# A change to a kernel

A Trainium2 kernel in Tile for eight cores. Each change is traced through the code before it is run; then its result is given, and at the end why.

## The inputs

From the reference program:

~~~python
kernel_name = 'mk_prb_d1_jaxref_r4_65530d'
_drawn_inputs = setup_float32
def setup_float32(seed: int=0):
    np.random.seed(seed)
    _w = jnp.asarray
    def _L0_attn_setup():
        import jax, jax.numpy as jnp
        import numpy as np
        B, S, D_MODEL, N_HEADS = (2, 512, 512, 16)
        HEAD_DIM = D_MODEL // N_HEADS
        ROPE_BASE = 10000.0
        def _rope_cos_sin(seq_len, head_dim, dtype):
            inv_freq = 1.0 / ROPE_BASE ** (jnp.arange(0, head_dim, 2, dtype=jnp.float32) / head_dim)
            t = jnp.arange(seq_len, dtype=jnp.float32)
            freqs = jnp.outer(t, inv_freq)
            emb = jnp.concatenate([freqs, freqs], axis=-1)
            return (jnp.cos(emb).astype(dtype), jnp.sin(emb).astype(dtype))
        def _rotate_half(x):
            half = x.shape[-1] // 2
            return jnp.concatenate([-x[..., half:], x[..., :half]], axis=-1)
        def _apply_rope(q, k):
            cos, sin = _rope_cos_sin(q.shape[2], q.shape[3], q.dtype)
            cos = cos[None, None]
            sin = sin[None, None]
            q = q * cos + _rotate_half(q) * sin
            k = k * cos + _rotate_half(k) * sin
            return (q, k)
        key = jax.random.key(0)
        kx, kq, kk, kv, ko = jax.random.split(key, 5)
        s = 1.0 / np.sqrt(D_MODEL)
        return {'x': jax.random.normal(kx, (B, S, D_MODEL), dtype=jnp.float32), 'Wq': jax.random.normal(kq, (D_MODEL, D_MODEL), dtype=jnp.float32) * s, 'Wk': jax.random.normal(kk, (D_MODEL, D_MODEL), dtype=jnp.float32) * s, 'Wv': jax.random.normal(kv, (D_MODEL, D_MODEL), dtype=jnp.float32) * s, 'Wo': jax.random.normal(ko, (D_MODEL, D_MODEL), dtype=jnp.float32) * s}
    _L0_attn_in = _L0_attn_setup()
    def _L0_ffn_setup():
        import jax, jax.numpy as jnp
        import numpy as np
        NUM_EXPERTS_PER_TOK = 2
        key = jax.random.key(0)
        k1, k2, k3, k4 = jax.random.split(key, 4)
        B, S, D, O, E = (4, 512, 512, 512, 8)
        x = jax.random.normal(k1, (B, S, D), dtype=jnp.float32)
        gate_w = jax.random.normal(k2, (E, D), dtype=jnp.float32) * (1.0 / np.sqrt(D))
        expert_w = jax.random.normal(k3, (E, O, D), dtype=jnp.float32) * (1.0 / np.sqrt(D))
        expert_b = jax.random.normal(k4, (E, O), dtype=jnp.float32) * 0.01
        return {'x': x, 'gate_w': gate_w, 'expert_w': expert_w, 'expert_b': expert_b}
    _L0_ffn_in = _L0_ffn_setup()
    _d = {'L0_attn_x': _L0_attn_in['x'], 'L0_attn_Wq': _L0_attn_in['Wq'], 'L0_attn_Wk': _L0_attn_in['Wk'], 'L0_attn_Wv': _L0_attn_in['Wv'], 'L0_attn_Wo': _L0_attn_in['Wo'], 'L0_ffn_gate_w': _L0_ffn_in['gate_w'], 'L0_ffn_expert_w': _L0_ffn_in['expert_w'], 'L0_ffn_expert_b': _L0_ffn_in['expert_b']}
    _x0 = _d['L0_attn_x']
    _d['L0_attn_x'] = jax.random.normal(jax.random.fold_in(jax.random.key(0), 1), (8, 512, 512), dtype=_x0.dtype)
    del _x0
    return _d
def setup_float32(seed=0):
    import zlib
    import numpy as np
    out = dict(_drawn_inputs(seed))
    spreads = {}
    factors = {'L0_ffn_expert_b': 8.0}
    for name, (base, spread) in spreads.items():
        noise = np.random.default_rng([zlib.crc32(name.encode()), seed]).standard_normal(out[name].shape)
        drawn = base * np.exp(spread * noise) if base else spread * noise
        out[name] = jnp.asarray(drawn.astype(out[name].dtype))
    for name, factor in factors.items():
        out[name] = (out[name] * factor).astype(out[name].dtype)
    return out
def setup_inputs():
    return {k: jnp.asarray(v).astype(jnp.bfloat16) for k, v in setup_float32(0).items()}
~~~

## The kernel

This version passes the check below.

~~~python
import numpy as np
from concourse import bass, mybir
from concourse.libnrt import (
    PhysicalAddress,
    get_dma_mask_from_physical,
    logical_to_physical_core_id,
)
DT = mybir.dt
BF = DT.bfloat16
FH = DT.float16
F32 = DT.float32
I32 = DT.int32
U16 = DT.uint16
AF = mybir.ActivationFunctionType
ALU = mybir.AluOpType
ET = mybir.EngineType
AX = mybir.AxisListType
S, D, H, HD, E = 512, 512, 16, 32, 8
C = 64
NT = S // 128
def input_shard_spec():
    return {"L0_attn_x": (("core_a", "core_b", "hbm"), None, None)}
def _rope_tables():
    import ml_dtypes
    inv = 1.0 / 10000.0 ** (np.arange(0, HD, 2, dtype=np.float32) / HD)
    fr = np.outer(np.arange(S, dtype=np.float32), inv)
    emb = np.concatenate([fr, fr], axis=-1).T
    sign = np.where(np.arange(HD) < HD // 2, -1.0, 1.0)[:, None]
    t = np.concatenate([np.tile(np.cos(emb), (4, 1)), np.tile(sign * np.sin(emb), (4, 1))], axis=1)
    return t.astype(ml_dtypes.bfloat16)
def _mats():
    import ml_dtypes
    before = np.triu(np.ones((128, 128), np.float32), 1)
    ones = np.ones((128, 128), np.float32)
    return np.concatenate([before, ones], axis=1).astype(ml_dtypes.bfloat16)
def _consts():
    import ml_dtypes
    io8 = np.tile(np.arange(E, dtype=np.float32), (128, 1))
    io64 = np.tile(np.arange(1, C + 1, dtype=np.float32), (128, 1))
    t = np.concatenate([_rope_tables().astype(np.float32), io8, io64], axis=1)
    return t.astype(ml_dtypes.bfloat16)
def _off():
    t = np.arange(E)[None, :] * 2 * C + np.arange(NT)[:, None] // 2 * C - 1
    return np.tile(t.reshape(1, NT * E), (128, 1)).astype(np.float32)
def _sel():
    import ml_dtypes
    return np.repeat(np.eye(E, dtype=np.float32), 128, axis=1).astype(ml_dtypes.bfloat16)
def kernel(tc, ins, outs):
    nc = tc.nc
    x_d = ins["L0_attn_x"]
    out = outs[0]
    v, sc, g, pe = nc.vector, nc.scalar, nc.gpsimd, nc.tensor
    d_mats = nc.inline_tensor(_mats())
    d_cst = nc.inline_tensor(_consts())
    d_sel = nc.inline_tensor(_sel())
    d_off = nc.inline_tensor(_off())
    keys_np = np.concatenate([np.tile(np.arange(S), (128, 1)), np.arange(128)[:, None] + 128 * np.arange(NT)[None, :]], axis=1)
    d_keys = nc.inline_tensor(keys_np.astype(np.float32))
    scale = 1.0 / float(np.sqrt(np.float32(HD)))
    with (
        tc.sbuf_pool(name="sb", bufs=1) as sb,
        tc.sbuf_pool(name="dn", bufs=1) as dn,
        tc.sbuf_pool(name="wk", bufs=2) as wk,
        tc.sbuf_pool(name="pTp", bufs=5) as pTp,
        tc.sbuf_pool(name="sw", bufs=1) as sw,
        tc.sbuf_pool(name="rq", bufs=8) as rq,
        tc.sbuf_pool(name="rp", bufs=8) as rp,
        tc.psum_pool(name="pss", bufs=2) as pss,
        tc.psum_pool(name="psv", bufs=1) as psv,
        tc.psum_pool(name="pso", bufs=3) as pso,
    ):
        every = sb.tile([128, E, NT, D], BF, name="every")
        x = sb.tile([128, NT, D], BF, name="x")
        xr = x_d[0].rearrange("(t p) d -> p t d", p=128)
        mats = sb.tile([128, 256], BF, name="mats")
        cst = sb.tile([128, 2 * S + E + C], BF, name="cst")
        sel = sb.tile([8, E, 128], BF, name="sel")
        gw = sb.tile([8, D], BF, name="gw")
        eb = sb.tile([40, D], BF, name="eb")
        wT = {}
        xT = dn.tile([128, 4, S], BF, name="xT", tag="0")
        def load(k, src):
            tag = {"Wq": "1", "Wk": "2", "Wv": "3"}.get(k)
            wT[k] = (dn if tag else sb).tile([128, 4, 512], BF, name="w" + str(k), tag=tag or "w" + str(k))
            nc.sync.dma_start_transpose(out=wT[k][:], in_=src)
        sc.preload_act_table_set("natural_log_exp_and_others")
        nc.sync.dma_start(out=x[:, 0:1], in_=xr[:, 0:1])
        nc.scalar.dma_start(out=x[:, 1:2], in_=xr[:, 1:2])
        nc.sync.dma_start(out=x[:, 2:3], in_=xr[:, 2:3])
        nc.scalar.dma_start(out=x[:, 3:4], in_=xr[:, 3:4])
        nc.scalar.dma_start(out=mats[:], in_=d_mats[:, :])
        load("Wq", ins["L0_attn_Wq"][:, :])
        load("Wk", ins["L0_attn_Wk"][:, :])
        nc.sync.dma_start(out=cst[:], in_=d_cst[:, :])
        nc.sync.dma_start(out=gw[:], in_=ins["L0_ffn_gate_w"][:, :])
        nc.sync.dma_start_transpose(out=xT[:], in_=x_d[0])
        load("Wv", ins["L0_attn_Wv"][:, :])
        off = sb.tile([128, NT, E], F32, name="off")
        nc.sync.dma_start(out=off[:].rearrange("p h e -> p (h e)"), in_=d_off[:, :])
        rows_d = tc.dram_tile([E * 2 * C, D], BF, name="rows_d")
        zero = sb.tile([128, 512], BF, name="zero")
        v.memset(zero[:].bitcast(F32), 0.0)
        nc.sync.dma_start(
            out=rows_d[:, :].rearrange("(p r) d -> p r d", r=8), in_=zero[:, None, :].to_broadcast([128, 8, D])
        )
        for h in range(2):
            nc.sync.dma_start(out=eb[32 * h : 32 * h + 8, :], in_=ins["L0_ffn_expert_b"][:, :])
        nc.sync.dma_start(out=sel[:].rearrange("p e m -> p (e m)"), in_=d_sel[:, :])
        for e in range(E):
            load(e, ins["L0_ffn_expert_w"][e])
        cos, sin = cst[:, 0:512], cst[:, 512:1024]
        io8 = cst[:, 2 * S : 2 * S + E]
        io64 = cst[:, 2 * S + E :]
        before, ones = (mats[:, 128 * k : 128 * k + 128] for k in range(2))
        warm = zero
        pw = pso.tile([128, S], F32, name="pw", tag="o")
        for k in range(8):
            pe.matmul(pw[:], lhsT=warm[:, 0:128], rhs=warm[:], start=True, stop=True)
        ident = sb.tile([128, 128], BF, name="ident")
        idn = ident[:]
        g.memset(idn, 1.0)
        g.affine_select(
            out=idn, in_=idn, pattern=[[-1, 128]], compare_op=ALU.is_equal, fill=0.0, base=0, channel_multiplier=1
        )
        tri = sb.tile([128, 128], BF, name="tri")
        g.memset(tri[:], 1.0)
        g.affine_select(
            out=tri[:], in_=tri[:], pattern=[[1, 128]], compare_op=ALU.is_ge, fill=0.0, base=0, channel_multiplier=-1
        )
        eps = sb.tile([128, 1], F32, name="eps")
        v.memset(eps[:], 1e-5)
        onef = sb.tile([128, 128], F32, name="onef")
        g.memset(onef[:], 1.0)
        xnT = sb.tile([128, 4, S], BF, name="xnT")
        xn = sb.tile([128, NT, D], BF, name="xn")
        st = sb.tile([128, NT, 6], F32, name="st")
        mv = sb.tile([128, NT, 2], F32, name="mv")
        rs = sb.tile([128, NT], F32, name="rs")
        nm = sb.tile([128, NT], F32, name="nm")
        def stats(t):
            v.bn_stats(st[:, t, :], x[:, t, :])
            v.bn_aggr(mv[:, t, :], st[:, t, :])
            sc.activation(rs[:, t : t + 1], mv[:, t, 1:2], AF.Ln, bias=eps[:])
            sc.activation(rs[:, t : t + 1], rs[:, t : t + 1], AF.Exp, scale=-0.5)
        def normalise(t):
            v.tensor_scalar(xn[:, t, :], x[:, t, :], mv[:, t, 0:1], rs[:, t : t + 1], op0=ALU.subtract, op1=ALU.mult)
            tp = pso.tile([128, 4, 128], BF, name="tp", tag="o")
            for d in range(4):
                pe.transpose(tp[:, d, :], xn[:, t, d * 128 : d * 128 + 128], idn)
            sc.activation(xnT[:, :, t * 128 : t * 128 + 128], tp[:], AF.Copy)
        gT = sb.tile([128, 4, 8], BF, name="gT")
        shp = [128, NT, E]
        L = sb.tile([128, NT, E], F32, name="L")
        top = sb.tile([128, NT, 8], F32, name="top")
        ti = sb.tile([128, NT, 8], U16, name="ti")
        w12 = sb.tile([128, 2, NT], F32, name="w12")
        e2 = sb.tile([128, NT], F32, name="e2")
        gs = sb.tile([128, E], F32, name="gs")
        wg = sb.tile([128, NT, E], BF, name="wg")
        oh = sb.tile([128, 2, NT, E], F32, name="oh")
        wgT = sb.tile([40, 2, 128], BF, name="wgT")
        wgs = sb.tile([8, S], BF, name="wgs")
        mk = sb.tile([128, NT, E], BF, name="mk")
        slot = sb.tile([128, NT, E], BF, name="slot")
        one = {i: sb.tile([128, E, C], BF, name="one%d" % i) for i in (2, 0)}
        Xs = [sb.tile([128, 4, E, 2 * C], BF, name="Xs%d" % p) for p in range(2)]
        ys = [sb.tile([128, E, D], BF, name="ys%d" % p) for p in range(2)]
        def gate_weights():
            tg = pso.tile([128, 4, 8], BF, name="tg", tag="o")
            for d in range(4):
                pe.transpose(tg[:, d, :], gw[:, d * 128 : d * 128 + 128], idn[0:8, 0:8])
            v.tensor_copy(gT[:], tg[:])
        def gate():
            pl = pso.tile([128, NT + 1, E], F32, name="pl", tag="o")
            for d in range(4):
                pe.matmul(pl[:, NT, :], lhsT=ones, rhs=gT[:, d, :], start=d == 0, stop=d == 3)
            for t in range(NT):
                for d in range(4):
                    pe.matmul(pl[:, t, :], lhsT=xT[:, d, t * 128 : t * 128 + 128], rhs=gT[:, d, :], start=d == 0, stop=d == 3)
            v.tensor_copy(gs[:], pl[:, NT, :])
            v.tensor_tensor(L[:], gs[:, None, :].to_broadcast(shp), nm[:, :, None].to_broadcast(shp), op=ALU.mult)
            v.tensor_tensor(L[:], L[:], pl[:, 0:NT, :], op=ALU.add)
            for t in range(NT):
                v.max(top[:, t, :], L[:, t, :])
            for t in range(NT):
                v.max_index(ti[:, t, :], top[:, t, :], L[:, t, :])
            for k in range(2):
                v.tensor_tensor(oh[:, k], io8[:, None, :].to_broadcast(shp), ti[:, :, k : k + 1].to_broadcast(shp), op=ALU.is_equal)
            v.tensor_tensor(mk[:], oh[:, 0], oh[:, 1], op=ALU.add)
        def place():
            pp = pso.tile([128, NT, E], F32, name="pp", tag="o")
            pe.matmul(pp[:].rearrange("p t e -> p (t e)"), lhsT=before, rhs=mk[:].rearrange("p t e -> p (t e)"), start=True, stop=True)
            v.scalar_tensor_tensor(slot[:], pp[:], 1.0, mk[:], op0=ALU.add, op1=ALU.mult)
        sh = [128, E, C]
        def mark(i):
            v.tensor_tensor(
                one[i][:],
                io64[:, None, :].to_broadcast(sh),
                slot[:, i, :, None].to_broadcast(sh),
                op=ALU.is_equal,
            )
        def differ():
            v.tensor_tensor(e2[:], top[:, :, 1], top[:, :, 0], op=ALU.subtract)
            v.tensor_tensor(e2[:], e2[:], rs[:], op=ALU.mult)
        def weigh():
            sc.activation(e2[:], e2[:], AF.Exp)
            v.tensor_scalar(w12[:, 0], e2[:], 1.0, None, op0=ALU.add)
            v.reciprocal(w12[:, 0], w12[:, 0])
            v.tensor_tensor(w12[:, 1], e2[:], w12[:, 0], op=ALU.mult)
            for k in range(2):
                v.tensor_tensor(oh[:, k], oh[:, k], w12[:, k, :, None].to_broadcast(shp), op=ALU.mult)
            v.tensor_tensor(wg[:], oh[:, 0], oh[:, 1], op=ALU.add)
        def dispatch_two(i, dd, engines):
            p, h = i % 2, i // 2
            pd = pss.tile([128, 2, E, C], F32, name="pd2", tag="s")
            for k in range(2):
                d = 2 * dd + k
                pe.matmul(
                    pd[:, k],
                    lhsT=xn[:, i, d * 128 : d * 128 + 128],
                    rhs=one[i][:],
                    start=True,
                    stop=True,
                )
            for k in range(2):
                (sc.copy if engines[k] == "a" else v.tensor_copy)(Xs[p][:, 2 * dd + k, :, h * C : h * C + C], pd[:, k])
        ad = sb.tile([128, NT, E], F32, name="ad")
        over = sb.tile([128, NT, E], F32, name="over")
        at4 = sb.tile([128, 2, NT, E], F32, name="at4")
        rowf = sb.tile([128, 2, NT], F32, name="rowf")
        row = sb.tile([128, 2, NT], I32, name="row")
        def slot_rows():
            v.tensor_tensor(ad[:], slot[:], off[:], op=ALU.add)
            v.tensor_scalar(over[:], slot[:], float(C), 65536.0, op0=ALU.is_gt, op1=ALU.mult)
        def token_rows():
            v.tensor_tensor(ad[:], ad[:], over[:], op=ALU.add)
            v.tensor_tensor(at4[:], oh[:], ad[:, None, :, :].to_broadcast([128, 2, NT, E]), op=ALU.mult)
            v.reduce_sum(rowf[:], at4[:], axis=AX.X)
            v.tensor_copy(row[:], rowf[:])
        scatters = []
        def scatter(i, k):
            put = g.indirect_dma_start(
                rows_d[:, :],
                bass.IndirectOffsetOnAxis(ap=row[:, k, i : i + 1], axis=0),
                xn[:, i, :],
                None,
                bounds_check=E * 2 * C - 1,
                oob_is_err=False,
            )
            for other in scatters:
                tc.declare_no_dep(put.ins, other, reason="different rows")
            scatters.append(put.ins)
        def gather(k):
            got = nc.sync.dma_start_transpose(
                out=Xs[1][:, :, 4 * k : 4 * k + 4, :].rearrange("p d e c -> p d (e c)"), in_=rows_d[k * 512 : k * 512 + 512, :]
            )
            for put in scatters:
                tc.add_manual_dep(
                    got.ins,
                    put.name,
                    mybir.DependencyInfo(mybir.DependencyClass.Sync, mybir.DependencyReason.DATA),
                    reason="reads the rows",
                )
        ys_d = [tc.dram_tile([E * 2 * C, D], BF, name="ys_d%d" % p) for p in range(2)]
        yt, dg = {}, {}
        def room(p):
            both = dn.tile([128, 2, 2, D], BF, name="yt%d" % p, tag="02"[p])
            g.memset(both[:].rearrange("p i k d -> p (i k d)").bitcast(F32), 0.0)
            for h in range(2):
                yt[p + 2 * h] = both[:, h]
        def diagonals():
            for i in (2, 0, 3, 1):
                for k in range(2):
                    dg[i, k] = sb.tile([128, 128], BF, name="dg%d%d" % (i, k))
                    g.tensor_scalar(dg[i, k][:], idn, w12[:, k, i : i + 1], None, op0=ALU.mult)
        def merge(i, po, cols=slice(0, D)):
            for k in range(2):
                pe.matmul(po[:, cols], lhsT=dg[i, k][:], rhs=yt[i][:, k, cols], start=False, stop=False)
        def store(p, e0, e1):
            nc.sync.dma_start(
                out=ys_d[p][e0 * 2 * C : e1 * 2 * C, :].rearrange("(e s) d -> s e d", s=2 * C), in_=ys[p][:, e0:e1, :]
            )
        def fetch(i, k):
            g.indirect_dma_start(
                yt[i][:, k, :],
                None,
                ys_d[i % 2][:, :],
                bass.IndirectOffsetOnAxis(ap=row[:, k, i : i + 1], axis=0),
                bounds_check=E * 2 * C - 1,
                oob_is_err=False,
            )
        def expert(p, e):
            py = pso.tile([128, D], F32, name="py", tag="o")
            for d in range(4):
                pe.matmul(py[:], lhsT=Xs[p][:, d, e, :], rhs=wT[e][:, d, :], start=d == 0, stop=d == 3)
            if (e % 2 == 0 or e > 4) if p else e in (2, 3, 5, 7):
                sc.activation(ys[p][:, e, :], py[:], AF.Copy)
            else:
                v.tensor_copy(ys[p][:, e, :], py[:])
        def gate_transposed():
            tw = pso.tile([40, 2, 128], BF, name="tw", tag="o")
            for t in range(NT):
                h = t // 2
                pe.transpose(tw[32 * h : 32 * h + 8, t % 2, :], wg[:, t, :], idn, tile_position=(0, 32 * h))
            for h in range(2):
                v.tensor_copy(wgT[32 * h : 32 * h + 8], tw[32 * h : 32 * h + 8])
        def bias(p, po, cols=slice(0, D), start=False):
            for h in range(2):
                rows = slice(32 * h, 32 * h + 8)
                pe.matmul(po[h][:, cols], lhsT=wgT[rows, p, :], rhs=eb[rows, cols], start=start, stop=False, tile_position=(32 * h, 0))
        def bias_even():
            for i in (2, 0):
                pos[i] = pso.tile([128, D], F32, name="po", tag="o")
            bias(0, [pos[0], pos[2]], start=True)
        def safe_gates():
            tw = pso.tile([8, S], BF, name="tws", tag="o")
            for t in range(NT):
                pe.transpose(tw[:, t * 128 : t * 128 + 128], wg[:, t, :], idn)
            v.tensor_copy(wgs[:], tw[:])
        qk = sb.tile([128, 4, 2, S], BF, name="qk")
        t12 = {}
        pqs = {}
        def rotations(z, oo):
            for b in range(2):
                pq = pqs[z, oo]
                qs = rq.tile([128, S], BF, name="qs")
                sc.activation(qs[:], pq[b], AF.Copy)
                g.tensor_tensor(qk[:, 2 * oo + b, z], qs[:], cos, op=ALU.mult)
                t12[z, 2 * oo + b] = qs
        halves = list(range(HD // 2, HD)) + list(range(HD // 2))
        def twist(z, o, engine=v):
            t2 = rp.tile([128, S], BF, name="t2")
            v.stream_shuffle(t2[:], t12[z, o][:], halves)
            engine.tensor_tensor(t2[:], t2[:], sin, op=ALU.mult)
            t12[z, o] = t2
        def q_product():
            for oo in range(2):
                pq = pss.tile([128, 2, S], F32, name="pq", tag="s")
                pqs[0, oo] = [pq[:, 0], pq[:, 1]]
            stats(0)
            stats(1)
            normalise(0)
            for t in range(NT):
                if t + 2 < NT:
                    stats(t + 2)
                if t + 1 < NT:
                    normalise(t + 1)
                ts = slice(t * 128, t * 128 + 128)
                for o in range(4):
                    for d in range(4):
                        pe.matmul(
                            pqs[0, o // 2][o % 2][:, ts],
                            lhsT=wT["Wq"][:, d, o * 128 : o * 128 + 128],
                            rhs=xnT[:, d, ts],
                            start=d == 0,
                            stop=d == 3,
                        )
            v.tensor_scalar(nm[:], mv[:, :, 0], -1.0, None, op0=ALU.mult)
        def k_product(oo):
            if oo:
                pq = pss.tile([128, 2, S], F32, name="pq", tag="s")
                pq = [pq[:, 0], pq[:, 1]]
            else:
                pq = [pso.tile([128, S], F32, name="pq", tag="o")[:] for _ in range(2)]
            for b in range(2):
                for d in range(4):
                    c0 = (2 * oo + b) * 128
                    pe.matmul(pq[b], lhsT=wT["Wk"][:, d, c0 : c0 + 128], rhs=xnT[:, d, :], start=d == 0, stop=d == 3)
            pqs[1, oo] = pq
        def rotate(z, o):
            v.tensor_tensor(qk[:, o, z], qk[:, o, z], t12[z, o][:], op=ALU.add)
        V = sb.tile([128, NT, H, HD + 1], BF, name="V")
        g.memset(V[:, :, :, HD : HD + 1], 1.0)
        def values(t):
            pv = pso.tile([128, D], F32, name="pv", tag="o")
            for d in range(4):
                pe.matmul(pv[:], lhsT=xnT[:, d, t * 128 : t * 128 + 128], rhs=wT["Wv"][:, d, :], start=d == 0, stop=d == 3)
            sc.activation(V[:, t, :, 0:HD], pv[:].rearrange("p (h d) -> p h d", d=HD), AF.Copy)
        mine = sb.tile([128, NT, D], BF, name="mine")
        sums = sb.tile([128, NT, H], F32, name="sums")
        aTs = sb.tile([128, NT, 4, 128], BF, name="aTs")
        ds = bass.ds
        def transposed(i, atf, d0=0, d1=4, engine="dve"):
            tpa = pso.tile([128, 4, 128], BF, name="tpa", tag="o")
            for d in range(d0, d1):
                pe.transpose(tpa[:, d, :], atf[:, d * 128 : d * 128 + 128], idn)
            if engine == "both":
                sc.copy(aTs[:, i, 0:2], tpa[:, 0:2])
                v.tensor_copy(aTs[:, i, 2:4], tpa[:, 2:4])
            else:
                v.tensor_copy(aTs[:, ds(i, 1), d0:d1], tpa[:, None, d0:d1])
        ats, pTs = {}, {}
        def flat(i):
            at, w = ats[i]
            return at[:, w].rearrange("p h d -> p (h d)")
        def scores(units, engine):
            blocks = [(i, q, j) for i, q in units for j in range(i)] + [(i, q, i) for i, q in units]
            n = 128 * len(blocks)
            m = 128 * len(units)
            ps = [pss.tile([128, 2, 512], F32, name="ps", tag="s") for _ in range(2)]
            for c, (i, q, j) in enumerate(blocks):
                for r in range(4):
                    p0 = 32 * r
                    pe.matmul(
                        ps[r // 2][:, r % 2, c * 128 : c * 128 + 128],
                        lhsT=qk[p0 : p0 + 32, q, 1, j * 128 : j * 128 + 128],
                        rhs=qk[p0 : p0 + 32, q, 0, i * 128 : i * 128 + 128],
                        start=True,
                        stop=True,
                        tile_position=(p0, 0),
                    )
            for k in range(2):
                pT = pTp.tile([128, 2, 512], BF, name="pT")
                sc.activation(pT[:, :, 0:n], ps[k][:, :, 0:n], AF.Exp, scale=scale)
                last = pT[:, :, n - m : n].rearrange("p r (b t) -> p r b t", t=128)
                if engine is g:
                    g.affine_select(
                        out=last,
                        in_=last,
                        pattern=[[0, 2], [0, m // 128], [1, 128]],
                        compare_op=ALU.is_ge,
                        fill=0.0,
                        base=0,
                        channel_multiplier=-1,
                    )
                else:
                    v.tensor_tensor(last, last, tri[:, None, None, :].to_broadcast([128, 2, m // 128, 128]), op=ALU.mult)
                for c, (i, q, j) in enumerate(blocks):
                    for r in range(2):
                        pTs[i, j, 4 * q + 2 * k + r] = pT[:, r, c * 128 : c * 128 + 128]
        av = psv.tile([128, 2, 4, HD + 1], F32, name="av")
        at2 = sb.tile([128, 2, H, HD], BF, name="at2")
        def mix(units):
            m = len(units)
            i0, q0 = units[0]
            same = units[-1][0] == i0
            for w, (i, q) in enumerate(units):
                if i not in ats:
                    at = wk.tile([128, 1, H, HD], BF, name="at") if same else at2
                    ats[i] = (at, 0 if same else w)
            for w, (i, q) in enumerate(units):
                for r in range(4):
                    for j in range(i + 1):
                        pe.matmul(
                            av[:, w, r, :],
                            lhsT=pTs[i, j, 4 * q + r],
                            rhs=V[:, j, 4 * q + r, :],
                            start=j == 0,
                            stop=j == i,
                        )
            h = slice(4 * q0, 4 * q0 + 4)
            t0 = {2: 0, 3: 2, 1: 3}[i0]
            if m == 1 or not same:
                at = ats[i0][0][:, 0:m, h, :]
                sm = sums[:, t0 : t0 + m, h, None]
            else:
                at = ats[i0][0][:, 0, 4 * q0 : 4 * q0 + 8, :].rearrange("p (w h) c -> p w h c", w=2)
                sm = sums[:, t0, 4 * q0 : 4 * q0 + 8, None].rearrange("p (w h) c -> p w h c", w=2)
            rc = wk.tile([128, 2, 4, 1], F32, name="rc")
            v.reciprocal(rc[:, 0:m], av[:, 0:m, :, HD : HD + 1])
            v.tensor_tensor(at, av[:, 0:m, :, 0:HD], rc[:, 0:m].to_broadcast([128, m, 4, HD]), op=ALU.mult)
            v.tensor_copy(sm, av[:, 0:m, :, HD : HD + 1])
        at_s = sw.tile([128, H, HD], BF, name="at_s")
        keys = sw.tile([128, S + NT], F32, name="keys")
        def safe_heads(i, o):
            for r in range(4):
                p0 = 32 * r
                h = o * 4 + r
                ps = pss.tile([128, 2, 512], F32, name="ps", tag="s")
                qh = sw.tile([32, 1, 128], BF, name="qh")
                kh = sw.tile([32, 1, S], BF, name="kh")
                sc.activation(qh[:], qk[p0 : p0 + 32, ds(o, 1), 0, ds(i * 128, 128)], AF.Copy)
                sc.activation(kh[:], qk[p0 : p0 + 32, ds(o, 1), 1, :], AF.Copy)
                pe.matmul(ps[:, 0, :], lhsT=qh[:, 0, :], rhs=kh[:, 0, :], start=True, stop=True)
                sf = sw.tile([128, 512], F32, name="sf")
                v.tensor_scalar(sf[:], keys[:, 0:S], keys[:, ds(i + S, 1)], -3.0e38, op0=ALU.is_gt, op1=ALU.mult)
                v.scalar_tensor_tensor(sf[:], ps[:, 0, :], scale, sf[:], op0=ALU.mult, op1=ALU.add)
                mx = sw.tile([128, 1], F32, name="mx")
                v.reduce_max(mx[:], sf[:], axis=AX.X)
                v.tensor_scalar(sf[:], sf[:], mx[:], None, op0=ALU.subtract)
                P = sw.tile([128, 512], BF, name="P")
                sc.activation(P[:], sf[:], AF.Exp)
                tpp = pso.tile([128, 4, 128], BF, name="tpp", tag="o")
                for j in range(NT):
                    pe.transpose(tpp[:, j, :], P[:, j * 128 : j * 128 + 128], idn)
                PT = sw.tile([128, 4, 128], BF, name="PT")
                v.tensor_copy(PT[:], tpp[:])
                av = pso.tile([128, 1, HD + 1], F32, name="avs", tag="o")
                for j in range(NT):
                    pe.matmul(
                        av[:, 0, :],
                        lhsT=PT[:, j, :],
                        rhs=V[:, j, ds(h, 1), :].rearrange("p a c -> p (a c)"),
                        start=j == 0,
                        stop=j == NT - 1,
                    )
                rc = sw.tile([128, 1], F32, name="rcs")
                v.reciprocal(rc[:], av[:, 0, HD : HD + 1])
                v.tensor_scalar(at_s[:, ds(h, 1), :], av[:, :, 0:HD], rc[:], None, op0=ALU.mult)
        pos = {}
        def dense(i):
            po = pso.tile([128, D], F32, name="po", tag="o")
            for e in range(E):
                pb = pso.tile([128, 128], F32, name="pb", tag="o")
                pe.matmul(pb[:], lhsT=sel[:, e, :], rhs=wgs[:, ds(i * 128, 128)], start=True, stop=True)
                wb = sw.tile([128, 128], BF, name="wb")
                sc.activation(wb[:], pb[:], AF.Copy)
                xe = sw.tile([128, 4, 128], BF, name="xe")
                v.tensor_tensor(xe[:], xnT[:, :, ds(i * 128, 128)], wb[:, None, :].to_broadcast([128, 4, 128]), op=ALU.mult)
                for d in range(4):
                    pe.matmul(po[:], lhsT=xe[:, d, :], rhs=wT[e][:, d, :], start=e == 0 and d == 0, stop=False)
            return po
        def outgoing(i, c0, c1, po, added):
            dst = mine[:, ds(i, 1), c0:c1]
            if added == "act":
                sc.activation(dst, po[:, None, c0:c1], AF.Copy)
            elif added:
                v.tensor_copy(dst, po[:, None, c0:c1])
            else:
                v.tensor_tensor(dst, po[:, None, c0:c1], x[:, ds(i, 1), c0:c1], op=ALU.add)
        def wo(i, po, cols=slice(0, D)):
            for d in range(4):
                lhsT = aTs[:, ds(i, 1), d, :].rearrange("p a t -> p (a t)")
                pe.matmul(po[:, cols], lhsT=lhsT, rhs=wT["Wo"][:, d, cols], start=False, stop=d == 3)
        def complete(i, po=None):
            slow = po is not None
            if slow:
                pe.matmul(po[:], lhsT=wgs[:, ds(i * 128, 128)], rhs=eb[0:8, :], start=False, stop=False)
            else:
                po = pos[i]
            if not slow:
                merge(i, po)
            wo(i, po)
            for c in range(0, D, 256):
                outgoing(i, c, c + 256, po, False)
        pieces = [(2, 0, 256), (2, 256, 512), (0, 0, 512), (3, 0, 256), (3, 256, 512), (1, 0, 256), (1, 256, 512)]
        def send_pieces(ks):
            for arm in tc.SwitchCoreId([ET.Pool, ET.SP], n=128):
                r = arm.logical % 8
                base = arm.logical - r
                phys = [logical_to_physical_core_id(base + q, arm.node_id_4) for q in range(8)]
                if r == 0 and 0 in ks:
                    cc.wait_entry_barrier(synchronizes=[every[:]])
                for k in ks:
                    i, c0, c1 = pieces[k]
                    recv = cc.sems[k]
                    if r == 0:
                        own = {0: (0, 1), 1: (), 4: (4, 5), 5: (6,), 6: ()}.get(k, (k,))
                        for j in own:
                            t, a0, a1 = pieces[j]
                            nc.sync.dma_start(out=out[0, t * 128 : t * 128 + 128, a0:a1], in_=mine[:, t, a0:a1])
                        inc = sum(bin(get_dma_mask_from_physical(phys[q], phys[0])).count("1") for q in range(1, 8))
                        cc.wait_inc(recv, inc, acquire=[every[:, :, i, c0:c1]])
                        o_i = out[:, i * 128 : i * 128 + 128, c0:c1].rearrange("b p d -> p b d")
                        nc.sync.dma_start(out=o_i[:, 1:8], in_=every[:, 1:8, i, c0:c1])
                    else:
                        pa = PhysicalAddress.from_phys(phys[0])
                        cc.remote_dma(
                            every[:, r, i, c0:c1],
                            mine[:, i, c0:c1],
                            remote_sem=recv,
                            pid=pa.pnc,
                            routing_id=pa.rid,
                            dma_engine_mask=get_dma_mask_from_physical(phys[r], phys[0]),
                        )
        group = [list(range(8))]
        flag = sb.tile([128, 1], F32, name="flag")
        flags = sb.tile([128, 8, 1], F32, name="flags")
        ri = sb.tile([128, 1], I32, name="ri")
        def check():
            ok = sb.tile([128, NT * H], F32, name="ok")
            oks = sb.tile([128, 1], F32, name="oks")
            sf = sums[:].rearrange("p t h -> p (t h)")
            v.tensor_scalar(ok[:], sf, 1e-25, None, op0=ALU.is_ge)
            v.scalar_tensor_tensor(ok[:], sf, 1e25, ok[:], op0=ALU.is_le, op1=ALU.mult)
            v.reduce_sum(oks[:], ok[:], axis=AX.X)
            most = sb.tile([128, 1], F32, name="most")
            v.reduce_max(most[:], slot[:].rearrange("p t e -> p (t e)"), axis=AX.X)
            v.tensor_scalar(most[:], most[:], float(C), None, op0=ALU.is_le)
            v.tensor_tensor(oks[:], oks[:], most[:], op=ALU.mult)
            pc = pso.tile([128, 1], F32, name="pc", tag="o")
            pe.matmul(pc[:], lhsT=onef[:], rhs=oks[:], start=True, stop=True)
            v.tensor_scalar(flag[:], pc[:], float(128 * NT * H) - 0.5, None, op0=ALU.is_lt)
        cc = None
        with tc.manual_schedule(engines={ET.PE, ET.Pool, ET.DVE, ET.Activation, ET.SP}):
            q_product()
            gate_weights()
            rotations(0, 0)
            twist(0, 0)
            twist(0, 1)
            rotations(0, 1)
            twist(0, 2, g)
            k_product(0)
            gate()
            rotations(1, 0)
            k_product(1)
            rotations(1, 1)
            place()
            mark(2)
            slot_rows()
            rotate(0, 0)
            values(0)
            twist(1, 0)
            dispatch_two(2, 0, "aa")
            mark(0)
            values(1)
            dispatch_two(2, 1, "aa")
            rotate(1, 0)
            dispatch_two(0, 0, "aa")
            values(2)
            differ()
            token_rows()
            twist(1, 1)
            rotate(0, 1)
            twist(0, 3)
            scatter(1, 0)
            scatter(1, 1)
            scatter(3, 0)
            scatter(3, 1)
            gather(0)
            dispatch_two(0, 1, "aa")
            weigh()
            values(3)
            rotate(1, 1)
            twist(1, 2)
            steps = [((2, q), (0, q)) for q in range(4)] + [((3, q),) for q in range(4)]
            steps += [((1, 0), (1, 1)), ((1, 2), (1, 3))]
            fill = [(4, expert, (0, 0)), (0, rotate, (0, 2)), (4, expert, (0, 1)), (0, rotate, (1, 2))]
            fill += [(4, expert, (0, 2)), (0, twist, (1, 3)), (0, rotate, (0, 3)), (0, rotate, (1, 3))]
            fill += [(4, expert, (0, 3)), (0, store, (0, 0, 4)), (0, room, (0,)), (0, room, (1,)), (0, diagonals, ()), (4, expert, (0, 4))]
            fill += [(4, expert, (0, 5)), (4, expert, (0, 6)), (4, expert, (0, 7)), (1, gate_transposed, ())]
            done = 0.0
            n = len(steps)
            def step(u, after):
                scores(steps[u], g if u < 2 else v)
                after()
                if u:
                    mix(steps[u - 1])
            def early(u):
                nonlocal done
                while fill and done < 7.0 * u + 7:
                    c, f, a = fill.pop(0)
                    f(*a)
                    done += c
            for u in range(5):
                step(u, lambda: early(u))
            assert not fill
            gather(1)
            store(0, 4, 8)
            load("Wo", ins["L0_attn_Wo"][:, :])
            for i in (2, 0):
                for k in range(2):
                    fetch(i, k)
            step(5, lambda: [expert(1, e) for e in range(3)])
            transposed(2, flat(2))
            transposed(0, flat(0))
            g.memset(every[:, 0, 0, 0:2].bitcast(F32), 0.0)
        with (
            tc.collective(replica_groups=group, shared_outs=[every[:], flags[:]], sems=NT + 4) as cc,
            tc.manual_schedule(engines={ET.PE, ET.Pool, ET.DVE, ET.Activation, ET.SP}),
        ):
            scores(steps[6], v)
            for e in (3, 4, 5):
                expert(1, e)
            store(1, 0, 6)
            mix(steps[5])
            bias_even()
            complete(2)
            expert(1, 6)
            expert(1, 7)
            store(1, 6, 8)
            send_pieces((0, 1))
            scores(steps[7], v)
            mix(steps[6])
            complete(0)
            for k in range(2):
                fetch(3, k)
            scores(steps[8], v)
            mix(steps[7])
            send_pieces((2,))
            for k in range(2):
                fetch(1, k)
            scores(steps[9], v)
            transposed(3, flat(3))
            mix(steps[8])
            po1, po3 = [], []
            cols = [slice(256 * k, 256 * k + 256) for k in range(2)]
            for k in range(2):
                po1.append(pso.tile([128, D], F32, name="po", tag="o"))
                if k:
                    po3.append(pss.tile([128, 2, D], F32, name="po3", tag="s")[:, 0])
                else:
                    po3.append(pso.tile([128, D], F32, name="po", tag="o"))
                bias(1, [po1[k], po3[k]], cols[k], start=True)
                pe.matmul(po1[k][:, cols[k]], lhsT=idn, rhs=x[:, 1, cols[k]], start=False, stop=False)
            mix(steps[9])
            for k in range(2):
                merge(3, po3[k], cols[k])
                wo(3, po3[k], cols[k])
                outgoing(3, cols[k].start, cols[k].stop, po3[k], False)
            transposed(1, flat(1), 0, 4, "both")
            for k in range(2):
                merge(1, po1[k], cols[k])
                wo(1, po1[k], cols[k])
                outgoing(1, cols[k].start, cols[k].stop, po1[k], "act" if k else "dve")
            check()
            send_pieces((3, 4, 5, 6))
            cc.remote_dma_broadcast_einops(flags[:], flag[:], remote_sem=cc.sems[NT + 3], repeat="R p f -> S p R f")
            cc.wait_inc(cc.sems[NT + 3], 16, acquire=[flags[:]])
            v.reduce_sum(flag[:], flags[:].rearrange("p r f -> p (r f)"), axis=AX.X)
            v.tensor_copy(ri[:], flag[:])
        rv = nc.values_load(ri[0:1, 0:1], min_val=0, max_val=8)
        with tc.If(rv > 0):
            nc.sync.dma_start(out=keys[:], in_=d_keys[:, :])
            safe_gates()
            with tc.For_i(0, NT, 1) as i:
                with tc.For_i(0, 4, 1) as o:
                    safe_heads(i, o)
                transposed(i, at_s[:].rearrange("p h d -> p (h d)"))
                complete(i, dense(i))
            with tc.collective(replica_groups=group, shared_outs=[every[:]], sems=1) as cc2:
                cc2.remote_dma_broadcast_einops(every[:], mine[:], remote_sem=cc2.sems[0], repeat="R p t d -> S p R t d")
                cc2.wait_inc(cc2.sems[0], 16, acquire=[every[:]])
            nc.sync.dma_start(out=out.rearrange("b (t p) d -> p b t d", p=128), in_=every[:])
~~~

## The check

Each version is built for the chip and then run in the instruction-level simulator with its race detector on. The run must end, and the outputs must be finite and agree with the reference within bounds. A version can fail by a data race, a semaphore race, a deadlock, NaN or inf, wrong values, a read of memory that it has not written, or a refusal by the build. The simulator fills memory that was never written with NaN and refuses most reads of bytes that still belong to an earlier tile. Tile gives a tile its slot at its first write; tiles of one tag take their slots in the order in which the code first writes them, while other ready work may be reordered; a deadlock over slots is found when the kernel is built. The race detector takes semaphore waits and drains, with what follows from them, as order. Queue order serves between TensorE's matmuls and transposes, except in the row-tile case below; on another engine it does not order a compute instruction's write after an earlier compute instruction's read, whatever the distance. It also counts as data races, when nothing orders them, two engines on one PSUM bank and 32-partition quadrant, reads included; two matmuls from different row tiles of one tiling mode into one bank and quadrant; and two Pool instructions in which different Q7 cores both read or both write the same 16 partitions, the cores being counted from each operand's start partition. A wait on an engine's compute instruction covers its earlier compute instructions. Most reads of SBUF or PSUM bytes last written under another tensor's name are refused, padding included.

## Change 1, to the kernel above

~~~diff
--- before.py
+++ after.py
@@ -275,7 +275,7 @@
                     g.tensor_scalar(dg[i, k][:], idn, w12[:, k, i : i + 1], None, op0=ALU.mult)
         def merge(i, po, cols=slice(0, D)):
             for k in range(2):
-                pe.matmul(po[:, cols], lhsT=dg[i, k][:], rhs=yt[i][:, k, cols], start=False, stop=False)
+                pe.matmul(po[:, cols], lhsT=dg[i, k][:], rhs=yt[i][:, k, cols], start=False, stop=k == 1)
         def store(p, e0, e1):
             nc.sync.dma_start(
                 out=ys_d[p][e0 * 2 * C : e1 * 2 * C, :].rearrange("(e s) d -> s e d", s=2 * C), in_=ys[p][:, e0:e1, :]
@@ -293,7 +293,10 @@
             py = pso.tile([128, D], F32, name="py", tag="o")
             for d in range(4):
                 pe.matmul(py[:], lhsT=Xs[p][:, d, e, :], rhs=wT[e][:, d, :], start=d == 0, stop=d == 3)
-            if (e % 2 == 0 or e > 4) if p else e in (2, 3, 5, 7):
+            if (p, e) == (1, 7):
+                sc.copy(ys[p][:, e, 0:288], py[:, 0:288])
+                v.tensor_copy(ys[p][:, e, 288:D], py[:, 288:D])
+            elif e in (0, 2, 4) if p else e in (2, 3, 5, 7):
                 sc.activation(ys[p][:, e, :], py[:], AF.Copy)
             else:
                 v.tensor_copy(ys[p][:, e, :], py[:])
@@ -393,7 +396,7 @@
         def flat(i):
             at, w = ats[i]
             return at[:, w].rearrange("p h d -> p (h d)")
-        def scores(units, engine):
+        def scores(units, engine, later=False):
             blocks = [(i, q, j) for i, q in units for j in range(i)] + [(i, q, i) for i, q in units]
             n = 128 * len(blocks)
             m = 128 * len(units)
@@ -409,9 +412,18 @@
                         stop=True,
                         tile_position=(p0, 0),
                     )
+            pt = []
             for k in range(2):
                 pT = pTp.tile([128, 2, 512], BF, name="pT")
+                pt.append(pT)
                 sc.activation(pT[:, :, 0:n], ps[k][:, :, 0:n], AF.Exp, scale=scale)
+                for c, (i, q, j) in enumerate(blocks):
+                    for r in range(2):
+                        pTs[i, j, 4 * q + 2 * k + r] = pT[:, r, c * 128 : c * 128 + 128]
+                if not later:
+                    mask(pT, n, m, engine)
+            return lambda: [mask(pT, n, m, engine) for pT in pt]
+        def mask(pT, n, m, engine):
                 last = pT[:, :, n - m : n].rearrange("p r (b t) -> p r b t", t=128)
                 if engine is g:
                     g.affine_select(
@@ -425,9 +437,6 @@
                     )
                 else:
                     v.tensor_tensor(last, last, tri[:, None, None, :].to_broadcast([128, 2, m // 128, 128]), op=ALU.mult)
-                for c, (i, q, j) in enumerate(blocks):
-                    for r in range(2):
-                        pTs[i, j, 4 * q + 2 * k + r] = pT[:, r, c * 128 : c * 128 + 128]
         av = psv.tile([128, 2, 4, HD + 1], F32, name="av")
         at2 = sb.tile([128, 2, H, HD], BF, name="at2")
         def mix(units):
@@ -518,19 +527,19 @@
                 v.tensor_copy(dst, po[:, None, c0:c1])
             else:
                 v.tensor_tensor(dst, po[:, None, c0:c1], x[:, ds(i, 1), c0:c1], op=ALU.add)
-        def wo(i, po, cols=slice(0, D)):
+        def wo(i, po, cols=slice(0, D), last=False):
             for d in range(4):
                 lhsT = aTs[:, ds(i, 1), d, :].rearrange("p a t -> p (a t)")
-                pe.matmul(po[:, cols], lhsT=lhsT, rhs=wT["Wo"][:, d, cols], start=False, stop=d == 3)
+                pe.matmul(po[:, cols], lhsT=lhsT, rhs=wT["Wo"][:, d, cols], start=False, stop=last and d == 3)
         def complete(i, po=None):
             slow = po is not None
             if slow:
                 pe.matmul(po[:], lhsT=wgs[:, ds(i * 128, 128)], rhs=eb[0:8, :], start=False, stop=False)
             else:
                 po = pos[i]
+            wo(i, po, last=slow)
             if not slow:
                 merge(i, po)
-            wo(i, po)
             for c in range(0, D, 256):
                 outgoing(i, c, c + 256, po, False)
         pieces = [(2, 0, 256), (2, 256, 512), (0, 0, 512), (3, 0, 256), (3, 256, 512), (1, 0, 256), (1, 256, 512)]
@@ -545,7 +554,7 @@
                     i, c0, c1 = pieces[k]
                     recv = cc.sems[k]
                     if r == 0:
-                        own = {0: (0, 1), 1: (), 4: (4, 5), 5: (6,), 6: ()}.get(k, (k,))
+                        own = {0: (0, 1), 3: (3, 4), 5: (5, 6), 2: (2,)}.get(k, ())
                         for j in own:
                             t, a0, a1 = pieces[j]
                             nc.sync.dma_start(out=out[0, t * 128 : t * 128 + 128, a0:a1], in_=mine[:, t, a0:a1])
@@ -578,9 +587,11 @@
             v.reduce_max(most[:], slot[:].rearrange("p t e -> p (t e)"), axis=AX.X)
             v.tensor_scalar(most[:], most[:], float(C), None, op0=ALU.is_le)
             v.tensor_tensor(oks[:], oks[:], most[:], op=ALU.mult)
-            pc = pso.tile([128, 1], F32, name="pc", tag="o")
-            pe.matmul(pc[:], lhsT=onef[:], rhs=oks[:], start=True, stop=True)
-            v.tensor_scalar(flag[:], pc[:], float(128 * NT * H) - 0.5, None, op0=ALU.is_lt)
+            return oks
+        def raise_flag(oks):
+            pc = pss.tile([128, 2, 512], F32, name="pc", tag="s")[:, 0, 0:1]
+            pe.matmul(pc, lhsT=onef[:], rhs=oks[:], start=True, stop=True)
+            v.tensor_scalar(flag[:], pc, float(128 * NT * H) - 0.5, None, op0=ALU.is_lt)
         cc = None
         with tc.manual_schedule(engines={ET.PE, ET.Pool, ET.DVE, ET.Activation, ET.SP}):
             q_product()
@@ -659,33 +670,36 @@
             tc.collective(replica_groups=group, shared_outs=[every[:], flags[:]], sems=NT + 4) as cc,
             tc.manual_schedule(engines={ET.PE, ET.Pool, ET.DVE, ET.Activation, ET.SP}),
         ):
-            scores(steps[6], v)
-            for e in (3, 4, 5):
-                expert(1, e)
-            store(1, 0, 6)
-            mix(steps[5])
+            expert(1, 3)
+            expert(1, 4)
+            store(1, 0, 5)
+            mask6 = scores(steps[6], v, True)
+            expert(1, 5)
+            expert(1, 6)
+            store(1, 5, 7)
+            mask6()
             bias_even()
             complete(2)
-            expert(1, 6)
             expert(1, 7)
-            store(1, 6, 8)
+            store(1, 7, 8)
             send_pieces((0, 1))
-            scores(steps[7], v)
+            mix(steps[5])
+            mask7 = scores(steps[7], v, True)
             mix(steps[6])
+            mask7()
             complete(0)
             for k in range(2):
                 fetch(3, k)
-            scores(steps[8], v)
+            mask8 = scores(steps[8], v, True)
             mix(steps[7])
+            transposed(3, flat(3))
+            mask8()
             send_pieces((2,))
             for k in range(2):
                 fetch(1, k)
-            scores(steps[9], v)
-            transposed(3, flat(3))
-            mix(steps[8])
             po1, po3 = [], []
             cols = [slice(256 * k, 256 * k + 256) for k in range(2)]
-            for k in range(2):
+            def half(k):
                 po1.append(pso.tile([128, D], F32, name="po", tag="o"))
                 if k:
                     po3.append(pss.tile([128, 2, D], F32, name="po3", tag="s")[:, 0])
@@ -693,19 +707,27 @@
                     po3.append(pso.tile([128, D], F32, name="po", tag="o"))
                 bias(1, [po1[k], po3[k]], cols[k], start=True)
                 pe.matmul(po1[k][:, cols[k]], lhsT=idn, rhs=x[:, 1, cols[k]], start=False, stop=False)
+                wo(3, po3[k], cols[k])
+            half(0)
+            mask9 = scores(steps[9], v, True)
+            mix(steps[8])
+            half(1)
+            mask9()
             mix(steps[9])
             for k in range(2):
                 merge(3, po3[k], cols[k])
-                wo(3, po3[k], cols[k])
                 outgoing(3, cols[k].start, cols[k].stop, po3[k], False)
             transposed(1, flat(1), 0, 4, "both")
+            send_pieces((3, 4))
+            oks = check()
+            for k in range(2):
+                wo(1, po1[k], cols[k])
+            raise_flag(oks)
+            cc.remote_dma_broadcast_einops(flags[:], flag[:], remote_sem=cc.sems[NT + 3], repeat="R p f -> S p R f")
             for k in range(2):
                 merge(1, po1[k], cols[k])
-                wo(1, po1[k], cols[k])
                 outgoing(1, cols[k].start, cols[k].stop, po1[k], "act" if k else "dve")
-            check()
-            send_pieces((3, 4, 5, 6))
-            cc.remote_dma_broadcast_einops(flags[:], flag[:], remote_sem=cc.sems[NT + 3], repeat="R p f -> S p R f")
+            send_pieces((5, 6))
             cc.wait_inc(cc.sems[NT + 3], 16, acquire=[flags[:]])
             v.reduce_sum(flag[:], flags[:].rearrange("p r f -> p (r f)"), axis=AX.X)
             v.tensor_copy(ri[:], flag[:])
~~~

### Trace

1. Hunks in order.
- `merge`: `stop=False` becomes `stop=k == 1`; the `po` accumulation groups.
- `expert`: case (1, 7) splits the copy of `py` (tag "o") between ACT (columns 0:288) and DVE (288:512); the engine choice for other p=1 experts changes.
- `scores`: gains `later`, fills `pTs` earlier and returns a closure; `mask` becomes a function.
- `wo`: `stop=last and d == 3`. `complete`: `wo` before `merge`.
- `send_pieces`: the `own` table.
- `check` / `raise_flag`: split; `pc` moves from tag "o" to tag "s".
- Collective block: experts, scores, masks, mixes, stores reordered; `half(k)`; flag broadcast before the last sends.

2. Flags of the accumulation groups. For `pos[2]`: `bias(..., start=True)`, four `wo` with `last=False`, two `merge`, the second with `stop`. One start, one stop, the stop last. For `po3[k]`: bias start, four `wo(3)`, `merge(3)` with stop. For `po1[k]`: bias start, identity times `x`, `wo(1)`, `merge(1)` with stop. On the slow path `merge` is skipped and `wo(i, po, last=slow)` stops at d=3. The Trainium skill's PSUM page says a start clears bits over the whole 2 KiB bank; each of these groups has its own tile and bank, with no second start in it. Reordering the additions changes only fp32 rounding. Closed.

3. Row tiles. `bias` with h=1 uses `tile_position=(32, 0)` into `po3[k]`; the next write there is now `wo`, a 128-row matmul. Is that a row-tile conflict? It is not two tiles of one tiling mode. Within `bias`, h=0 and h=1 go to different tiles, and in `scores`, r=0..3 go to four banks (`ps[r // 2][:, r % 2]`, each 512 fp32). Closed.

4. `expert(1, 7)`. `sc.copy(ys[p][:, e, 0:288], py[:, 0:288])` and `v.tensor_copy(ys[p][:, e, 288:D], py[:, 288:D])` read one bank from two engines. Unsynchronised, that is a collision even for reads at disjoint columns. Tile orders any same-bank pair of two engines within a tensor, and both reads are of the one tile `py`; so the copies run one after the other. The outputs are disjoint SBUF columns, covering 0:512. `store(1, 7, 8)` reads both and waits for both. PSUM reads by ACT and DVE are legal. Closed by bank tracking on `py`.

5. Engine choice. `elif e in (0, 2, 4) if p else e in (2, 3, 5, 7)` parses as a conditional whose two branches are membership tests. p=0 is as before; p=1 gives ACT 0, 2, 4 and DVE 1, 3, 5, 6. Stores cover 0–5, 5–7, 7–8, all eight experts, each after its copy: 0..4 before `store(1, 0, 5)`, 5 and 6 before the second, 7 before the third. `fetch(3, k)` comes after all three, so every row of `ys_d[1]` has a writer.

6. Masks. Does any `mix` read an unmasked `pT`? Scores 6: `mask6()` is before `mix(steps[6])`. Scores 7: `mask7()` follows `mix(steps[6])` and precedes `mix(steps[7])`. Scores 8: `mask8()` follows `mix(steps[7])`, precedes `mix(steps[8])`. Scores 9: `mask9()` precedes `mix(steps[9])`. For `later=False` the mask is inside the loop. `pTs` holds access patterns only, so filling it earlier reads nothing. The lambda's comprehension variable `pT` walks `pt`, which is local to its own call; `n`, `m`, `engine` are captured per call too. Closed.

7. Slots of `pT`, 5 of them. At scores 6 the two of step 5 are still live because `mix(steps[5])` comes later: 2+2=4. The two of step 4 were released by `mix(steps[4])`, issued in `step(5, ...)` earlier on PE. `mix(steps[5])` is before scores 7, so then 6 and 7 make 4. Scores 8 with 7: 4. Scores 9 with 8: 4. No allocation needs a later mix.

8. `av` has one buffer. `mix(steps[5])` matmuls wait for the DVE reads of mix 4; later mixes alternate the same way in program order. On DVE, `mask7` stands after the mix 6 normalisation, whose PE work needs `mask6`, already earlier. `mask9` stands after mix 8's DVE work, whose PE work needs `mask8`. No DVE instruction precedes the one its PE producer needs.

9. Tag "o", three slots. `expert` 5 and 6 take slots and release on DVE copies before `mask6`. `bias_even` takes two. `complete(2)` releases one by `outgoing`, leaving `pos[0]`; `expert(1, 7)` takes another. `complete(0)` frees `pos[0]`. `transposed(3)` takes one and frees it. `half(0)` holds two (`po1[0]`, `po3[0]`), `half(1)` one more: full. `transposed(1, ...)` needs a fourth: it waits for `outgoing(3, ...)` with k=0, which reads `po3[0]` after `merge(3, ...)`, all earlier in the code. No cycle. `pc` no longer competes here: it would have found `po1[0]`, `po1[1]` and `tpa`.

10. Tag "s", two slots of two banks. Scores 9 takes both; its two Exp release both. `po3[1]` takes one in `half(1)`, after scores 9, and needs no mask. `pc` takes the other; `po3[1]` has also been read by then. Shape `[128, 2, 512]` sliced to `[:, 0, 0:1]` is [128, 1], and `raise_flag` passes `pc` without an index on both lines, consistent.

11. First reads of `aTs`. `half(0)` does `wo(3, ...)`; `transposed(3, flat(3))` is earlier, after `mix(steps[7])`, the unit (3, 3), so all 16 heads of `at` are written. `wo(1)` follows `transposed(1, ...)`, after `mix(steps[9])`. `complete(2)` and `complete(0)` use transposes from before the block. `merge(3)` needs `fetch(3, k)` and `merge(1)` needs `fetch(1, k)`, both issued earlier on Pool.

12. `own`. Pieces 0,1 at k=0; 2 at k=2; 3,4 at k=3; 5,6 at k=5: all seven once. Before `send_pieces((3, 4))` both halves of `outgoing(3)` are written; before `send_pieces((5, 6))` both halves of `outgoing(1)`. No `mine` read runs ahead of its writer.

13. Flag. `check()` reads `sums` after `mix(steps[9])`, the last writer. `flag` is written in `raise_flag`, then broadcast on `cc.sems[NT + 3]`, index 7 of 8; pieces use 0 to 6. Could the new order let another increment meet the wait for 16? No other line names index 7. Could core 0 hang? Its waits on sems 5 and 6 depend on the other cores' sends, and those cores wait on nothing from core 0 in those sends after entry; their flag broadcasts are issued before the sends. The final wait is after the last send everywhere. `v.reduce_sum(flag[:], ...)` still follows broadcast and wait. How the collective code orders the broadcast's local read is not printed; the changed lines keep that order.

14. Weighing. No race, slot cycle or unwritten read survives. The riskiest new access is the two-engine read of `py` in `expert(1, 7)`, closed by Tile's same-bank ordering within one tensor. The second is the earlier flag broadcast, closed by its separate semaphore. The version is forecast to pass.

Verdict before the run: it passes the check (chance of passing: 85 in 100).

### Result

The version passed the check.

## Why change 1 passed

A near version read memory that it had not written, or went out of bounds:

~~~text
concourse.bass_interp.WorkerFailure: Worker process crashed during simulation: 1 (exit code 1)
Worker 1 raised RuntimeError: Attempt to read data for sbuf tensor mine_233 (id: 63) accessed memory that's uninitialized
~~~

From that version to this one:

~~~diff
--- before.py
+++ after.py
@@ -555,5 +555,5 @@
                     recv = cc.sems[k]
                     if r == 0:
-                        own = {0: (0, 1), 1: (), 4: (4, 5), 5: (6,), 6: ()}.get(k, (k,))
+                        own = {0: (0, 1), 3: (3, 4), 5: (5, 6), 2: (2,)}.get(k, ())
                         for j in own:
                             t, a0, a1 = pieces[j]
~~~

The place that could most easily have broken is core 0's own output copy. The change splits `send_pieces((3, 4, 5, 6))` into `send_pieces((3, 4))`, placed before the `outgoing` calls for tile 1, and `send_pieces((5, 6))`, placed after them. Under the old table, `4: (4, 5)` made core 0, at k=4, also copy piece 5, which is `(1, 0, 256)`, from `mine` to `out`. That was sound in the passing kernel, because both `outgoing(1, ...)` calls stood before the one send.

The near version, which differs only in the `own` line, kept that table. At k=4 it reads `mine[:, 1, 0:256]` before `outgoing` has written it. That fits the message: `mine_233` "accessed memory that's uninitialized". The columns are likely, as the message names only the tensor.

The new table, `{0: (0, 1), 3: (3, 4), 5: (5, 6), 2: (2,)}`, copies pieces 3 and 4 after both `outgoing(3, ...)` calls, and pieces 5 and 6 after both for tile 1. Each of the seven pieces is copied once. The deciding rule, that memory must be written before it is read, comes from the check and the message. Tile can order a read after a write that the code has already issued; here the write came later in the code.

On a chip. No chip run of this version is shown, and a pass in the simulator leaves that open.

The trace in hindsight. The forecast was right. Step 12 decided it: it lists pieces 5,6 at k=5 and sets `send_pieces((3, 4))` after `outgoing(3)` and `send_pieces((5, 6))` after `outgoing(1)`; the near version copies piece 5 at k=4. Step 14 ranked the `py` copies as the riskiest access; the near run shows that the `own` table was one real hazard. The pass is consistent with the slot counts of steps 7, 9 and 10 and with the flag order of step 13. Step 13 rested in part on collective code that is not printed, as it says.

To carry over. When one send call is split and part of it moves ahead of the code that fills its source, go through every table keyed by piece and check that no entry of the earlier call reads a piece written only before the later one.
